# A change to a kernel

A Trainium2 kernel in Tile. Each change is traced through the code before it is run; then its result is given, and at the end why.

## The inputs

The reference program's inputs, by name, type and shape:

~~~text
x: float32 [2, 512, 128]
ctx_1024: float32 [2, 32, 128]
L0_attn_rms1_w: float32 [128]
L0_attn_rms2_w: float32 [128]
L0_attn_in_proj_w: float32 [128, 512]
L0_attn_conv_w: float32 [256, 1, 4]
L0_attn_conv_b: float32 [256]
L0_attn_x_proj_w: float32 [256, 96]
L0_attn_dt_proj_w: float32 [64, 256]
L0_attn_dt_proj_b: float32 [256]
L0_attn_A_log: float32 [256, 16]
L0_attn_D_skip: float32 [256]
L0_attn_out_proj_w: float32 [256, 128]
L0_attn_router_w: float32 [128, 8]
L0_attn_Wg: float32 [8, 128, 512]
L0_attn_Wu: float32 [8, 128, 512]
L0_attn_Wd: float32 [8, 512, 128]
L0_xattn_Wq: float32 [128, 128]
L0_xattn_Wkv: float32 [128, 256]
L0_xattn_Wo: float32 [128, 128]
L0_xattn_rel_bias: float32 [32, 16]
L0_ffn_Wqkv: float32 [6, 128, 3072]
L0_ffn_q_scale: float32 [6, 64]
L0_ffn_k_scale: float32 [6, 64]
L0_ffn_Wo: float32 [6, 1024, 128]
L0_ffn_ln_g: float32 [6, 128]
L0_ffn_ln_b: float32 [6, 128]
L0_ffn_W1: float32 [6, 128, 682]
L0_ffn_b1: float32 [6, 682]
L0_ffn_W2: float32 [6, 341, 128]
L0_ffn_b2: float32 [6, 128]
~~~

## The kernel

This version passes the check below.

~~~python
import math
from contextlib import ExitStack
import numpy as np
import concourse.bass as bass
import concourse.tile as tile
from concourse import mybir
from concourse.masks import make_identity
from concourse._compat import with_exitstack
F32 = mybir.dt.float32
BF16 = mybir.dt.bfloat16
AF = mybir.ActivationFunctionType
ALU = mybir.AluOpType
AX = mybir.AxisListType
PSUM = bass.MemoryType.PSUM
DRAM = bass.MemoryType.DRAM
B, S, D = 2, 512, 128
NT = B * S
P = 128
DI, NS, KC, DTR, NE, FF = 256, 16, 4, 64, 8, 512
XH, XK, NBUCKET, NREL = 16, 32, 32, 543
RELP = 640
DEPTH, H, DH, WIN = 6, 16, 64, 32
QK_SCALE = 8.0
INNER = H * DH
DFF = 341
FCH = [(0, 128), (128, 128), (256, 85)]
EPS = 1e-5
NEG = -1e30
C_RMS1, C_RMS2 = 0, 1
C_CONVW = 2
C_CONVB = C_CONVW + 8
C_DTB = C_CONVB + 2
C_DSKIP = C_DTB + 2
C_ALOG = C_DSKIP + 2
C_LNG = C_ALOG + 32
C_LNB = C_LNG + DEPTH
C_B1 = C_LNB + DEPTH
C_B2 = C_B1 + 6 * DEPTH
NCOL = C_B2 + DEPTH
K_MASK = 0
K_HOT = K_MASK + 1024
K_HM1 = K_HOT + 128
K_HM2 = K_HM1 + 16
K_LT = K_HM2 + 128
NCST = K_LT + 64
@with_exitstack
def decoder_kernel(ctx: ExitStack, tc: tile.TileContext, t: dict, out: bass.AP):
    nc = tc.nc
    mm, tr = nc.tensor.matmul, nc.tensor.transpose
    const = ctx.enter_context(tc.tile_pool(name="const", bufs=1))
    dram = ctx.enter_context(tc.tile_pool(name="scratch", bufs=1, space=DRAM))
    cols = const.tile([P, NCOL], F32, name="cols")
    nc.sync.dma_start(out=cols, in_=t["cols"])
    cst = const.tile([P, NCST], F32, name="cst")
    nc.sync.dma_start(out=cst, in_=t["cst"])
    ident = const.tile([P, P], F32, name="ident")
    make_identity(nc, ident)
    ones_inv = const.tile([P, P], F32, name="ones_inv")
    nc.gpsimd.memset(ones_inv, 1.0 / D)
    eps_c = const.tile([P, 1], F32, name="eps_c")
    nc.gpsimd.memset(eps_c, EPS)
    one_c = const.tile([P, 1], F32, name="one_c")
    nc.gpsimd.memset(one_c, 1.0)
    hot = const.tile([WIN, P], BF16, name="hot")
    nc.vector.tensor_copy(hot, cst[0:WIN, K_HOT : K_HOT + P])
    masks = const.tile([WIN, 2, S], BF16, name="masks")
    nc.vector.tensor_copy(masks, cst[0:WIN, K_MASK : K_MASK + 2 * S].rearrange("p (a s) -> p a s", a=2))
    def col(i, n=P):
        return cols[0:n, i : i + 1]
    xT = const.tile([P, NT], F32, name="xT")
    def bs(b):
        return slice(b * S, (b + 1) * S)
    def load_xT(xtok, ps):
        for b in range(B):
            pt = ps.tile([P, S], F32, tag="a", name=f"xt_{b}")
            for n in range(4):
                tr(pt[:, n * P : (n + 1) * P], xtok[:, 4 * b + n, :], ident)
            nc.vector.tensor_copy(xT[:, bs(b)], pt)
    def rms_T(src, wcol, dst, ps, tmp):
        for b in range(B):
            sq = tmp.tile([P, S], F32, tag="sq", name="rms_sq")
            nc.scalar.activation(sq, src[:, bs(b)], AF.Square)
            pm = ps.tile([P, S], F32, tag="a", name="rms_ps")
            mm(pm, ones_inv, sq, start=True, stop=True)
            sd = tmp.tile([P, S], F32, tag="sd", name="rms_sd")
            nc.scalar.activation(sd, pm, AF.Sqrt, bias=eps_c)
            nc.vector.reciprocal(sd, sd)
            nc.vector.scalar_tensor_tensor(
                dst[:, bs(b)], src[:, bs(b)], col(wcol), sd, ALU.mult, ALU.mult
            )
    def ln_T(src, dst, ps, tmp):
        pm = ps.tile([P, S], F32, tag="a", name="ln_mean")
        mm(pm, ones_inv, src, start=True, stop=True)
        xc = tmp.tile([P, S], F32, tag="xc", name="ln_xc")
        nc.vector.tensor_sub(xc, src, pm)
        sq = tmp.tile([P, S], F32, tag="sq", name="ln_sq")
        nc.scalar.activation(sq, xc, AF.Square)
        pv = ps.tile([P, S], F32, tag="a", name="ln_var")
        mm(pv, ones_inv, sq, start=True, stop=True)
        sd = tmp.tile([P, S], F32, tag="sd", name="ln_sd")
        nc.scalar.activation(sd, pv, AF.Sqrt, bias=eps_c)
        nc.vector.reciprocal(sd, sd)
        nc.vector.tensor_mul(dst, xc, sd)
    with tc.tile_pool(name="h1", bufs=1) as h1p, tc.tile_pool(name="moew", bufs=1) as wp:
        hT = h1p.tile([P, NT], F32, name="hT")
        xtok = wp.tile([P, NT // P, D], F32, name="xtok")
        nc.sync.dma_start(out=xtok, in_=t["x"].rearrange("b (n p) d -> p (b n) d", p=P))
        w_in = wp.tile([P, 2 * DI], F32, name="w_in")
        nc.sync.dma_start(out=w_in, in_=t["L0_attn_in_proj_w"])
        w_x = wp.tile([P, 2, DTR + 2 * NS], F32, name="w_x")
        nc.sync.dma_start(
            out=w_x, in_=t["L0_attn_x_proj_w"].rearrange("(c p) f -> p c f", p=P)
        )
        w_dt = wp.tile([DTR, DI], F32, name="w_dt")
        nc.sync.dma_start(out=w_dt, in_=t["L0_attn_dt_proj_w"])
        w_o = wp.tile([P, 2, D], F32, name="w_o")
        nc.sync.dma_start(
            out=w_o, in_=t["L0_attn_out_proj_w"].rearrange("(c p) f -> p c f", p=P)
        )
        w_r = wp.tile([P, NE], F32, name="w_r")
        nc.sync.dma_start(out=w_r, in_=t["L0_attn_router_w"])
        wg = wp.tile([P, NE, FF], F32, name="wg")
        wu = wp.tile([P, NE, FF], F32, name="wu")
        wd = wp.tile([P, NE, FF // P, D], F32, name="wd")
        for e in range(NE):
            nc.sync.dma_start(out=wg[:, e, :], in_=t["L0_attn_Wg"][e])
            nc.sync.dma_start(out=wu[:, e, :], in_=t["L0_attn_Wu"][e])
            nc.sync.dma_start(
                out=wd[:, e], in_=t["L0_attn_Wd"][e].rearrange("(c p) d -> p c d", p=P)
            )
        with ExitStack() as mctx:
            big = mctx.enter_context(tc.tile_pool(name="mbig", bufs=1))
            tmp = mctx.enter_context(tc.tile_pool(name="mtmp", bufs=2))
            psa = mctx.enter_context(tc.tile_pool(name="mpsa", bufs=2, space=PSUM))
            psb = mctx.enter_context(tc.tile_pool(name="mpsb", bufs=2, space=PSUM))
            psy = mctx.enter_context(tc.tile_pool(name="mpsy", bufs=2, space=PSUM))
            load_xT(xtok, psa)
            nT = big.tile([P, NT], F32, name="nT")
            rms_T(xT, C_RMS1, nT, psa, tmp)
            xpad = big.tile([P, 2, B, KC - 1 + S], F32, name="xpad")
            nc.gpsimd.memset(xpad[:, :, :, 0 : KC - 1], 0.0)
            sz = big.tile([P, 2, NT], F32, name="sz")
            xi = big.tile([P, 2, NT], F32, name="xi")
            dl = big.tile([P, 2, NT], F32, name="dl")
            dx = big.tile([P, 2, NT], F32, name="dx")
            acol = big.tile([P, 2 * NS], F32, name="acol")
            nc.scalar.activation(acol, cols[:, C_ALOG : C_ALOG + 2 * NS], AF.Exp)
            nc.vector.tensor_scalar_mul(acol, acol, -1.0)
            for c in range(4):
                for b in range(B):
                    pm = psa.tile([P, S], F32, tag="a", name="inproj")
                    mm(pm, w_in[:, c * P : (c + 1) * P], nT[:, bs(b)], start=True, stop=True)
                    if c < 2:
                        nc.vector.tensor_copy(xpad[:, c, b, KC - 1 :], pm)
                    else:
                        nc.scalar.activation(sz[:, c - 2, bs(b)], pm, AF.Silu)
            for hf in range(2):
                xo = xi[:, hf, :].rearrange("p (b s) -> p b s", b=B)
                w0 = C_CONVW + hf * KC
                nc.vector.tensor_scalar_mul(xo, xpad[:, hf, :, 0:S], col(w0))
                for k in range(1, KC):
                    nc.vector.scalar_tensor_tensor(
                        xo, xpad[:, hf, :, k : k + S], col(w0 + k), xo, ALU.mult, ALU.add
                    )
                nc.scalar.activation(
                    xi[:, hf, :], xi[:, hf, :], AF.Silu, bias=col(C_CONVB + hf)
                )
            bc = []
            for b in range(B):
                pd = psa.tile([P, S], F32, tag="a", name="dt_ps")
                for hf in range(2):
                    mm(pd[0:DTR], w_x[:, hf, 0:DTR], xi[:, hf, bs(b)], start=hf == 0, stop=hf == 1)
                dt = tmp.tile([DTR, S], F32, tag="dt", name="dt")
                nc.vector.tensor_copy(dt, pd[0:DTR])
                pb = psa.tile([P, S], F32, tag="a", name="bc_ps")
                for hf in range(2):
                    mm(pb[0 : 2 * NS], w_x[:, hf, DTR:], xi[:, hf, bs(b)], start=hf == 0, stop=hf == 1)
                bct = big.tile([2 * NS, S], F32, tag=f"bc{b}", name=f"bc{b}")
                nc.vector.tensor_copy(bct, pb[0 : 2 * NS])
                bc.append(bct)
                for hf in range(2):
                    pv = psa.tile([P, S], F32, tag="a", name="dl_ps")
                    mm(pv, w_dt[:, hf * P : (hf + 1) * P], dt, start=True, stop=True)
                    ea = tmp.tile([P, S], F32, tag="ea", name="sp_e")
                    nc.scalar.activation(ea, pv, AF.Abs, bias=col(C_DTB + hf))
                    nc.scalar.activation(ea, ea, AF.Exp, scale=-1.0)
                    la = tmp.tile([P, S], F32, tag="la", name="sp_l")
                    nc.scalar.activation(la, ea, AF.Ln, bias=one_c)
                    ra = tmp.tile([P, S], F32, tag="ra", name="sp_r")
                    nc.vector.tensor_scalar_add(ra, ea, 2.0)
                    nc.vector.reciprocal(ra, ra)
                    nc.vector.scalar_tensor_tensor(ra, ea, 2.0, ra, ALU.mult, ALU.mult)
                    nc.vector.tensor_max(la, la, ra)
                    dv = dl[:, hf, bs(b)]
                    nc.vector.tensor_scalar(
                        dv, pv, col(C_DTB + hf), 0.0, ALU.add, ALU.max
                    )
                    nc.gpsimd.tensor_add(dv, dv, la)
                    nc.gpsimd.tensor_mul(dx[:, hf, bs(b)], dv, xi[:, hf, bs(b)])
            for b in range(B):
                py = [
                    psy.tile([P, S], F32, tag="y", name=f"y_{b}_{hf}") for hf in range(2)
                ]
                for n in range(NS):
                    pb = psb.tile([P, S], F32, tag="bb", name="b_ps")
                    mm(pb, ident[0 : 2 * NS, n : n + 1].to_broadcast([2 * NS, P]), bc[b], start=True, stop=True)
                    pc = psb.tile([P, S], F32, tag="cb", name="c_ps")
                    mm(pc, ident[0 : 2 * NS, NS + n : NS + n + 1].to_broadcast([2 * NS, P]), bc[b], start=True, stop=True)
                    bb = tmp.tile([P, S], F32, tag="bbs", name="b_sb")
                    nc.scalar.copy(bb, pb)
                    for hf in range(2):
                        da = tmp.tile([P, S], F32, tag="da", name="da", bufs=3)
                        nc.scalar.activation(
                            da, dl[:, hf, bs(b)], AF.Exp,
                            scale=acol[:, hf * NS + n : hf * NS + n + 1],
                        )
                        db = tmp.tile([P, S], F32, tag="db", name="db", bufs=3)
                        nc.gpsimd.tensor_mul(db, dx[:, hf, bs(b)], bb)
                        hs = tmp.tile([P, S], F32, tag="hs", name="hs", bufs=3)
                        nc.vector.tensor_tensor_scan(hs, da, db, 0.0, ALU.mult, ALU.add)
                        nc.vector.tensor_mul(hs, hs, pc)
                        mm(py[hf], ident, hs, start=n == 0, stop=n == NS - 1)
                yg = tmp.tile([P, 2, S], F32, tag="yg", name="yg")
                for hf in range(2):
                    nc.vector.scalar_tensor_tensor(
                        yg[:, hf, :], xi[:, hf, bs(b)], col(C_DSKIP + hf), py[hf], ALU.mult, ALU.add
                    )
                    nc.gpsimd.tensor_mul(yg[:, hf, :], yg[:, hf, :], sz[:, hf, bs(b)])
                po = psa.tile([P, S], F32, tag="a", name="out_ps")
                for hf in range(2):
                    mm(po, w_o[:, hf, :], yg[:, hf, :], start=hf == 0, stop=hf == 1)
                nc.vector.tensor_add(hT[:, bs(b)], xT[:, bs(b)], po)
        with ExitStack() as mctx:
            big = mctx.enter_context(tc.tile_pool(name="ebig", bufs=1))
            tmp = mctx.enter_context(tc.tile_pool(name="etmp", bufs=2))
            psa = mctx.enter_context(tc.tile_pool(name="epsa", bufs=2, space=PSUM))
            psg = mctx.enter_context(tc.tile_pool(name="epsg", bufs=2, space=PSUM))
            nT = big.tile([P, NT], F32, name="n2T")
            rms_T(hT, C_RMS2, nT, psa, tmp)
            nc.gpsimd.tensor_add(hT, hT, xT)
            NTT = NT // P
            pr = psa.tile([P, NTT, NE], F32, tag="a", name="router_ps")
            for n in range(NTT):
                mm(pr[:, n, :], nT[:, n * P : (n + 1) * P], w_r, start=True, stop=True)
            lg = big.tile([P, NTT, NE], F32, name="lg")
            nc.vector.tensor_copy(lg, pr)
            other = lg.unsqueeze(2).to_broadcast([P, NTT, NE, NE])
            own = lg.unsqueeze(3).to_broadcast([P, NTT, NE, NE])
            gt = big.tile([P, NTT, NE, NE], F32, name="gt")
            eq = big.tile([P, NTT, NE, NE], F32, name="eq")
            nc.vector.tensor_tensor(gt, other, own, ALU.is_gt)
            nc.vector.tensor_tensor(eq, other, own, ALU.is_equal)
            lt = cst[:, K_LT : K_LT + 64].unsqueeze(1).to_broadcast([P, NTT, 64])
            eqv = eq.rearrange("p n e f -> p n (e f)")
            nc.vector.tensor_mul(eqv, eqv, lt)
            nc.vector.tensor_add(gt, gt, eq)
            keep = big.tile([P, NTT, NE], F32, name="keep")
            nc.vector.tensor_reduce(keep, gt, AX.X, ALU.add)
            nc.vector.tensor_scalar(keep, keep, 1.5, None, ALU.is_lt)
            mx = big.tile([P, NTT], F32, name="mx")
            nc.vector.tensor_reduce(mx, lg, AX.X, ALU.max)
            nc.vector.tensor_sub(lg, lg, mx.unsqueeze(2).to_broadcast([P, NTT, NE]))
            nc.scalar.activation(lg, lg, AF.Exp)
            sm = big.tile([P, NTT], F32, name="sm")
            nc.vector.tensor_reduce(sm, lg, AX.X, ALU.add)
            nc.vector.reciprocal(sm, sm)
            nc.vector.tensor_mul(lg, lg, sm.unsqueeze(2).to_broadcast([P, NTT, NE]))
            nc.vector.tensor_mul(keep, keep, lg)
            acc = big.tile([P, NTT, D], F32, name="acc")
            for e in range(NE):
                for b in range(B):
                    hid = tmp.tile([P, FF // P, S], F32, tag="hid", name="hid")
                    for c in range(FF // P):
                        pg = psg.tile([P, S], F32, tag="g", name="g_ps")
                        mm(pg, wg[:, e, c * P : (c + 1) * P], nT[:, bs(b)], start=True, stop=True)
                        pu = psg.tile([P, S], F32, tag="u", name="u_ps")
                        mm(pu, wu[:, e, c * P : (c + 1) * P], nT[:, bs(b)], start=True, stop=True)
                        sg = tmp.tile([P, S], F32, tag="sg", name="sg")
                        nc.scalar.activation(sg, pg, AF.Silu)
                        nc.vector.tensor_mul(hid[:, c, :], sg, pu)
                    pd = psg.tile([P, 4, D], F32, tag="d", name="d_ps")
                    for n in range(4):
                        for c in range(FF // P):
                            mm(
                                pd[:, n, :], hid[:, c, n * P : (n + 1) * P], wd[:, e, c, :],
                                start=c == 0, stop=c == FF // P - 1,
                            )
                    we = keep[:, 4 * b : 4 * b + 4, e : e + 1].to_broadcast([P, 4, D])
                    av = acc[:, 4 * b : 4 * b + 4, :]
                    if e == 0:
                        nc.vector.tensor_mul(av, pd, we)
                    else:
                        yw = tmp.tile([P, 4, D], F32, tag="yw", name="yw")
                        nc.vector.tensor_mul(yw, pd, we)
                        nc.gpsimd.tensor_add(av, av, yw)
            for b in range(B):
                pt = psa.tile([P, S], F32, tag="a", name="acc_t")
                for n in range(4):
                    tr(pt[:, n * P : (n + 1) * P], acc[:, 4 * b + n, :], ident)
                nc.vector.tensor_add(hT[:, bs(b)], hT[:, bs(b)], pt)
                ln_T(hT[:, bs(b)], xT[:, bs(b)], psa, tmp)
    lw = ctx.enter_context(tc.tile_pool(name="lw", bufs=2))
    rot = const.tile([P, 4, 4, DH], F32, name="rot")
    nc.sync.dma_start(out=rot, in_=t["rot"])
    def load_layer(i):
        wqkv = lw.tile([P, 3 * INNER], F32, tag="wqkv", name=f"wqkv_{i}")
        for j in range(3):
            sl = slice(j * INNER, (j + 1) * INNER)
            nc.sync.dma_start(out=wqkv[:, sl], in_=t["L0_ffn_Wqkv"][i][:, sl])
        wo = lw.tile([P, INNER // P, D], F32, tag="wo", name=f"wo_{i}")
        nc.sync.dma_start(out=wo, in_=t["L0_ffn_Wo"][i].rearrange("(c p) d -> p c d", p=P))
        w1 = lw.tile([P, 2 * DFF], F32, tag="w1", name=f"w1_{i}", bufs=1)
        nc.sync.dma_start(out=w1, in_=t["L0_ffn_W1"][i])
        w2 = lw.tile([P, 3, D], F32, tag="w2", name=f"w2_{i}", bufs=1)
        nc.sync.dma_start(
            out=w2[:, 0:2, :], in_=t["L0_ffn_W2"][i][0:256].rearrange("(c p) d -> p c d", p=P)
        )
        nc.sync.dma_start(out=w2[0 : DFF - 256, 2, :], in_=t["L0_ffn_W2"][i][256:DFF])
        qs = lw.tile([P, 4, DH], F32, tag="qs", name=f"qs_{i}", bufs=1)
        nc.sync.dma_start(out=qs, in_=t["qks"][i : i + 1].to_broadcast([P, 4, DH]))
        tab = lw.tile([P, 4, 4, DH], F32, tag="tab", name=f"tab_{i}")
        nc.gpsimd.tensor_mul(tab, rot, qs.unsqueeze(2).to_broadcast([P, 4, 4, DH]))
        return wqkv, wo, w1, w2, tab
    with ExitStack() as xctx:
        big = xctx.enter_context(tc.tile_pool(name="xbig", bufs=1))
        tmp = xctx.enter_context(tc.tile_pool(name="xtmp", bufs=2))
        psa = xctx.enter_context(tc.tile_pool(name="xpsa", bufs=4, space=PSUM))
        pst = xctx.enter_context(tc.tile_pool(name="xpst", bufs=1, space=PSUM))
        ctok = big.tile([B * XK, D], F32, name="ctok")
        nc.sync.dma_start(out=ctok, in_=t["ctx_1024"].rearrange("b k d -> (b k) d"))
        wq = big.tile([P, D], F32, name="xwq")
        nc.sync.dma_start(out=wq, in_=t["L0_xattn_Wq"])
        wkv = big.tile([P, 2 * D], F32, name="xwkv")
        nc.sync.dma_start(out=wkv, in_=t["L0_xattn_Wkv"])
        wo = big.tile([P, D], F32, name="xwo")
        nc.sync.dma_start(out=wo, in_=t["L0_xattn_Wo"])
        rb = big.tile([NBUCKET, XH], F32, name="rb")
        nc.sync.dma_start(out=rb, in_=t["L0_xattn_rel_bias"])
        oh = big.tile([NBUCKET, RELP], F32, name="oh")
        nc.sync.dma_start(out=oh, in_=t["onehot"])
        layer0 = load_layer(0)
        pb = psa.tile([P, RELP // P, XH], F32, tag="a", name="bias_ps")
        for j in range(RELP // P):
            mm(pb[:, j, :], oh[:, j * P : (j + 1) * P], rb, start=True, stop=True)
        brel = big.tile([P, RELP // P, XH], F32, name="brel")
        nc.vector.tensor_copy(brel, pb)
        bdram = dram.tile([RELP, XH], F32, name="bdram")
        nc.sync.dma_start(out=bdram.rearrange("(j p) h -> p j h", p=P), in_=brel)
        bias = big.tile([P, S // P, XK * XH], F32, name="bias")
        for st in range(S // P):
            src = bass.AP(
                tensor=bdram.tensor, offset=bdram.offset + st * P * XH, ap=[[XH, P], [1, XK * XH]]
            )
            nc.sync.dma_start(out=bias[:, st, :], in_=src)
        pc = psa.tile([P, B * XK], F32, tag="a", name="ctx_t")
        tr(pc, ctok, ident[0 : B * XK, 0 : B * XK])
        cT = big.tile([P, B * XK], F32, name="cT")
        nc.vector.tensor_copy(cT, pc)
        crep = big.tile([P, B * XK, XH], F32, name="crep")
        nc.gpsimd.tensor_copy(crep, cT.unsqueeze(2).to_broadcast([P, B * XK, XH]))
        pk = psa.tile([P, B * XK], F32, tag="a", name="k_ps")
        mm(pk, wkv[:, 0:D], cT, start=True, stop=True)
        kT = big.tile([P, B * XK], F32, name="xkT")
        nc.vector.tensor_copy(kT, pk)
        kblk = big.tile([P, B * XK, XH], F32, name="kblk")
        nc.vector.tensor_mul(
            kblk,
            kT.unsqueeze(2).to_broadcast([P, B * XK, XH]),
            cst[:, K_HM1 : K_HM1 + XH].unsqueeze(1).to_broadcast([P, B * XK, XH]),
        )
        vblk = big.tile([P, B, 4, D], F32, name="vblk")
        for b in range(B):
            pv = psa.tile([P, 4, D], F32, tag="a", name="v_ps")
            for c in range(4):
                lhs = crep[:, b * XK + 8 * c : b * XK + 8 * c + 8, :].rearrange("p k h -> p (k h)")
                mm(pv[:, c, :], lhs, wkv[:, D : 2 * D], start=True, stop=True)
            nc.vector.tensor_mul(
                vblk[:, b], pv,
                cst[:, K_HM2 : K_HM2 + P].unsqueeze(1).to_broadcast([P, 4, P]),
            )
        for b in range(B):
            pq = psa.tile([P, S], F32, tag="a", name="q_ps")
            mm(pq, wq, xT[:, bs(b)], start=True, stop=True)
            qT = tmp.tile([P, S], F32, tag="qT", name="xqT")
            nc.scalar.copy(qT, pq)
            pp = [pst.tile([P, S], F32, tag=f"t{c}", name=f"pt_{c}") for c in range(4)]
            for st in range(S // P):
                psc = psa.tile([P, XK * XH], F32, tag="a", name="sc_ps")
                mm(
                    psc, qT[:, st * P : (st + 1) * P],
                    kblk[:, b * XK : (b + 1) * XK, :].rearrange("p k h -> p (k h)"),
                    start=True, stop=True,
                )
                s = tmp.tile([P, XK, XH], F32, tag="s", name="xs")
                sf = s.rearrange("p k h -> p (k h)")
                sh = s.rearrange("p k h -> p h k")
                nc.vector.tensor_add(sf, bias[:, st, :], psc)
                m = tmp.tile([P, XH], F32, tag="m", name="xm")
                nc.vector.tensor_reduce(m, sh, AX.X, ALU.max)
                nc.gpsimd.tensor_sub(s, s, m.unsqueeze(1).to_broadcast([P, XK, XH]))
                nc.scalar.activation(sf, sf, AF.Exp)
                nc.vector.tensor_reduce(m, sh, AX.X, ALU.add)
                nc.vector.reciprocal(m, m)
                nc.gpsimd.tensor_mul(s, s, m.unsqueeze(1).to_broadcast([P, XK, XH]))
                for c in range(4):
                    tr(pp[c][:, st * P : (st + 1) * P], sf[:, c * P : (c + 1) * P], ident)
            pa = tmp.tile([P, 4, S], F32, tag="pa", name="xpa", bufs=1)
            for c in range(4):
                nc.scalar.copy(pa[:, c, :], pp[c])
            pav = psa.tile([P, S], F32, tag="a", name="av_ps")
            for c in range(4):
                mm(pav, vblk[:, b, c, :], pa[:, c, :], start=c == 0, stop=c == 3)
            oT = tmp.tile([P, S], F32, tag="oT", name="xoT")
            nc.scalar.copy(oT, pav)
            po = psa.tile([P, S], F32, tag="a", name="xo_ps")
            mm(po, wo, oT, start=True, stop=True)
            y = tmp.tile([P, S], F32, tag="y", name="xy")
            nc.vector.tensor_add(y, xT[:, bs(b)], po)
            ln_T(y, xT[:, bs(b)], psa, tmp)
    big = ctx.enter_context(tc.tile_pool(name="lbig", bufs=1))
    tmp = ctx.enter_context(tc.tile_pool(name="ltmp", bufs=2))
    ftmp = ctx.enter_context(tc.tile_pool(name="lftmp", bufs=1))
    psa = ctx.enter_context(tc.tile_pool(name="lpsa", bufs=2, space=PSUM))
    pss = ctx.enter_context(tc.tile_pool(name="lpss", bufs=1, space=PSUM))
    psb = ctx.enter_context(tc.tile_pool(name="lpsb", bufs=2, space=PSUM))
    NTB = S // P
    DV = DH + 1
    z = big.tile([P, B, S + 2], F32, name="z")
    nc.gpsimd.memset(z[:, :, 0:2], 0.0)
    za = big.tile([P, B, S + 2], F32, name="za")
    nc.gpsimd.memset(za[:, :, 0:2], 0.0)
    for b in range(B):
        nc.gpsimd.tensor_copy(z[0:64, b, 1 : 1 + S], xT[0:64, bs(b)])
        nc.gpsimd.tensor_copy(z[64:128, b, 2 : 2 + S], xT[64:128, bs(b)])
    va = [big.tile([P, H, DV], F32, name=f"va{j}") for j in range(4)]
    vb = [big.tile([P, H, DV], F32, name=f"vb{j}") for j in range(3)]
    for v in va + vb:
        nc.gpsimd.memset(v, 1.0)
    mhalf = const.tile([P, 1], F32, name="mhalf")
    nc.gpsimd.memset(mhalf, -0.5)
    def swap_halves(ap):
        return bass.AP(
            tensor=ap.tensor, offset=ap.offset + DH // 2,
            ap=[list(ap.ap[0]), [DH, H], [-(DH // 2), 2], [1, DH // 2]],
        )
    def rsqrt(dst, v, na, n):
        nc.gpsimd.tensor_tensor(dst, v, mhalf.to_broadcast([P, n]), ALU.pow)
        nc.gpsimd.tensor_mul(na, v, dst)
        nc.gpsimd.tensor_mul(na, na, dst)
        nc.gpsimd.tensor_scalar(na, na, -0.5, 1.5, ALU.mult, ALU.add)
        nc.gpsimd.tensor_mul(dst, dst, na)
    class Tile:
        def __init__(self, n, i, b, ti, layer, prev):
            self.n, self.i, self.b, self.ti, self.layer = n, i, b, ti, layer
            self.prev = prev if ti else None
        def begin(self):
            self.xb = z[:, self.b, 1 + P * self.ti : 1 + P * (self.ti + 1)]
            self.ss = tmp.tile([P, 2, H], F32, tag="ss", name="ss")
            self.rn = tmp.tile([P, 2, H], F32, tag="rn", name="rn")
            self.na = tmp.tile([P, 2, H], F32, tag="na", name="na")
            self.rot = []
        def project(self, qk):
            w, tab, ti = self.layer[0], self.layer[4], self.ti
            pa = psa.tile([P, INNER], F32, tag="a", name="qk_ps")
            for hf in range(2):
                w0 = qk * INNER + hf * S
                mm(pa[:, hf * S : (hf + 1) * S], self.xb, w[:, w0 : w0 + S], start=True, stop=True)
            sq = tmp.tile([P, INNER], F32, tag="t2", name="sq", bufs=3)
            nc.scalar.activation(sq, pa, AF.Square)
            t1 = tmp.tile([P, H, DH], F32, tag="t1", name="t1", bufs=5)
            t2 = tmp.tile([P, H, DH], F32, tag="t2", name="t2", bufs=3)
            pah = pa.rearrange("p (h d) -> p h d", d=DH)
            nc.vector.tensor_mul(t1, pah, tab[:, 2 * qk, ti, :].unsqueeze(1).to_broadcast([P, H, DH]))
            nc.vector.tensor_mul(
                t2.rearrange("p h (x d) -> p h x d", x=2), swap_halves(pah),
                tab[:, 2 * qk + 1, ti, :].rearrange("p (x d) -> p x d", x=2)
                .unsqueeze(1).to_broadcast([P, H, 2, DH // 2]),
            )
            nc.gpsimd.tensor_add(t1, t1, t2)
            nc.vector.tensor_reduce(
                self.ss[:, qk], sq.rearrange("p (h d) -> p h d", d=DH), AX.X, ALU.add
            )
            self.rot.append(t1)
        def values(self):
            w, n, ti = self.layer[0], self.n, self.ti
            pv = psa.tile([P, INNER], F32, tag="a", name="v_ps")
            for hf in range(2):
                w0 = 2 * INNER + hf * S
                mm(pv[:, hf * S : (hf + 1) * S], self.xb, w[:, w0 : w0 + S], start=True, stop=True)
            v = self.v = va[n % 4]
            nc.scalar.copy(v[:, :, 0:DH], pv.rearrange("p (h d) -> p h d", d=DH))
            v2 = self.v2 = vb[n % 3]
            if ti:
                nc.sync.dma_start(out=v2[0:WIN], in_=va[(n - 1) % 4][P - WIN : P])
            nc.sync.dma_start(out=v2[WIN:P], in_=v[0 : P - WIN])
        def norm(self):
            nc.gpsimd.tensor_scalar_max(self.ss, self.ss, 1e-24)
            flat = [t_.rearrange("p a h -> p (a h)") for t_ in (self.rn, self.ss, self.na)]
            rsqrt(*flat, 2 * H)
            for qk in range(2):
                nc.gpsimd.tensor_mul(
                    self.rot[qk], self.rot[qk],
                    self.rn[:, qk].unsqueeze(2).to_broadcast([P, H, DH]),
                )
        def flip_q(self):
            self.qT = tmp.tile([P, H // 2, P], F32, tag="qT", name="qT")
            flip(self.rot[0].rearrange("p h d -> p (h d)"), self.qT)
        def flip_k(self):
            kT = self.kT = tmp.tile([P, H // 2, WIN + P], F32, tag="kT", name="kT", bufs=3)
            if self.prev:
                nc.gpsimd.tensor_copy(kT[:, :, 0:WIN], self.prev.kT[:, :, P : P + WIN])
            else:
                nc.gpsimd.memset(kT[:, :, 0:WIN], 0.0)
            flip(self.rot[1].rearrange("p h d -> p (h d)"), kT[:, :, WIN:])
        def scores(self):
            qT, kT = self.qT, self.kT
            ps = pss.tile([P, 2, 4, 2, 64], F32, tag="s", name="sim")
            for par in range(2):
                mm(
                    ps[:, par].rearrange("p g s k -> p (g s k)"), hot,
                    masks[:, 1 if self.ti == par == 0 else 0, :],
                    start=True, stop=False, skip_group_check=True,
                )
            for hg in range(4):
                for slot in range(2):
                    for c in range(2):
                        for par in range(2):
                            for r in range(2):
                                j, w = 2 * c + (r ^ par), 2 * slot + par
                                mm(
                                    ps[32 * j : 32 * j + 32, par, hg, slot, :],
                                    qT[64 * r : 64 * r + 64, 2 * hg + c, WIN * w : WIN * (w + 1)],
                                    kT[64 * r : 64 * r + 64, 2 * hg + c, WIN * w : WIN * (w + 2)],
                                    start=False, stop=True, skip_group_check=True,
                                )
            p3 = ps.rearrange("p a g s k -> p (a g s) k")
            m = tmp.tile([P, 16], F32, tag="m", name="m")
            nc.vector.tensor_reduce(m, p3, AX.X, ALU.max)
            s = tmp.tile([P, 16, 64], F32, tag="s", name="s")
            nc.vector.tensor_sub(s, p3, m.unsqueeze(2).to_broadcast([P, 16, 64]))
            self.sf = s.rearrange("p x k -> p (x k)")
            nc.scalar.activation(self.sf, self.sf, AF.Exp)
        def flip_p(self):
            self.pT = tmp.tile([P, 8, P], F32, tag="pT", name="pT", bufs=1)
            flip(self.sf, self.pT)
        def attend(self):
            pT = self.pT
            po = [psa.tile([P, 2, S], F32, tag="a", name=f"av{hh}") for hh in range(2)]
            for g in range(2):
                for c in range(2):
                    for r in range(2):
                        for hh in range(2):
                            for w in range(4):
                                slot, par = divmod(w, 2)
                                hg, j, i = 2 * hh + g, 2 * c + (r ^ par), 2 * c + r
                                rows, at = slice(64 * slot, 64 * slot + 64), (w + 2 * hh) % 4
                                mm(
                                    po[hh][32 * at : 32 * at + 32, g, i * DV : (i + 1) * DV],
                                    pT[rows, 4 * par + hg, 32 * j : 32 * j + 32],
                                    (self.v if par else self.v2)[rows, 4 * hg + i, :],
                                    start=True, stop=True,
                                )
            o = self.o = tmp.tile([P, H, DH], F32, tag="o", name="o")
            for hh in range(2):
                pe = po[hh][:, :, 0 : 4 * DV].rearrange("p g (i e) -> p g i e", e=DV)
                rd = tmp.tile([P, 2, 4], F32, tag="rd", name="rd")
                nc.vector.reciprocal(rd, pe[:, :, :, DH])
                nc.vector.tensor_mul(
                    o[:, 8 * hh : 8 * hh + 8, :].rearrange("p (g i) d -> p g i d", g=2),
                    pe[:, :, :, 0:DH], rd.unsqueeze(3).to_broadcast([P, 2, 4, DH]),
                )
        def flip_o(self):
            if self.ti % 2:
                self.oT = self.prev.oT
            else:
                self.oT = tmp.tile([P, H // 2, 2 * P], F32, tag="oT", name="oT")
            dst = self.oT[:, :, (self.ti % 2) * P : (self.ti % 2 + 1) * P]
            of = self.o.rearrange("p h d -> p (h d)")
            for g in range(2):
                pt = psb.tile([P, 4, P], F32, tag="b", name="t_ps")
                for n in range(4):
                    tr(pt[:, n, :], of[:, (4 * g + n) * P : (4 * g + n + 1) * P], ident)
                if g == 0:
                    nc.scalar.copy(dst[:, 0:4, :], pt)
                else:
                    nc.scalar.copy(
                        dst[:, 4:8, :].rearrange("p c (x t) -> p c x t", x=2),
                        bass.AP(
                            tensor=pt.tensor, offset=pt.offset + 64,
                            ap=[list(pt.ap[0]), [P, 4], [-64, 2], [1, 64]],
                        ),
                    )
        def out(self):
            if self.ti % 2 == 0:
                return
            wo_l, b, t0 = self.layer[1], self.b, (self.ti - 1) * P
            po = psb.tile([P, 2 * P], F32, tag="b", name="wo_ps")
            for c in range(INNER // P):
                mm(po, wo_l[:, c, :], self.oT[:, c, :], start=c == 0, stop=c == INNER // P - 1)
            for h0, at in ((0, 1), (64, 2)):
                sl = (slice(h0, h0 + 64), b, slice(at + t0, at + t0 + 2 * P))
                nc.vector.tensor_add(za[sl], z[sl], po[h0 : h0 + 64])
    def flip(src, dst):
        for g in range(2):
            pt = psb.tile([P, 4, P], F32, tag="b", name="t_ps")
            for n in range(4):
                tr(pt[:, n, :], src[:, (4 * g + n) * P : (4 * g + n + 1) * P], ident)
            nc.scalar.copy(dst[:, 4 * g : 4 * g + 4, :], pt)
    def centre(dst, src):
        pm = psb.tile([P, S], F32, tag="b", name="ln_mean")
        mm(pm, ones_inv, src, start=True, stop=True)
        nc.vector.tensor_sub(dst, src, pm)
        sq = ftmp.tile([P, S], F32, tag="fsq", name="ln_sq")
        nc.scalar.activation(sq, dst, AF.Square)
        return sq
    def rstd(sq):
        pv = psb.tile([P, NTB], F32, tag="b", name="ln_var")
        for n in range(NTB):
            mm(pv[:, n : n + 1], sq[:, n * P : (n + 1) * P], ones_inv[:, 0:1], start=True, stop=True)
        ve = ftmp.tile([P, NTB], F32, tag="ve", name="ln_ve")
        nc.vector.tensor_scalar_add(ve, pv, EPS)
        rs = ftmp.tile([P, NTB], F32, tag="rs", name="ln_rs")
        nv = ftmp.tile([P, NTB], F32, tag="nv", name="ln_nv")
        rsqrt(rs, ve, nv, NTB)
        return rs
    def spread(rs):
        sd = psb.tile([P, S], F32, tag="b", name="ln_sd")
        for n in range(NTB):
            mm(sd[:, n * P : (n + 1) * P], rs[:, n : n + 1].to_broadcast([P, P]), ident, start=True, stop=True)
        return sd
    def ffn(i, b, layer):
        w1, w2 = layer[2:4]
        xc = ftmp.tile([P, S], F32, tag="xc", name="ln_xc")
        sq = centre(xc, za[:, b, 1 : 1 + S])
        yield
        rs = rstd(sq)
        yield
        nc.vector.scalar_tensor_tensor(xc, xc, col(C_LNG + i), spread(rs), ALU.mult, ALU.mult)
        nc.gpsimd.tensor_scalar_add(xc, xc, col(C_LNB + i))
        yield
        hid = ftmp.tile([P, 3, S], F32, tag="hid", name="fhid")
        for c, (f0, fs) in enumerate(FCH):
            pg = psb.tile([P, S], F32, tag="b", name="fg_ps")
            mm(pg[0:fs], w1[:, DFF + f0 : DFF + f0 + fs], xc, start=True, stop=True)
            pa = psb.tile([P, S], F32, tag="b", name="fa_ps")
            mm(pa[0:fs], w1[:, f0 : f0 + fs], xc, start=True, stop=True)
            ge = ftmp.tile([P, S], F32, tag="ge", name="ge", bufs=2)
            nc.scalar.activation(ge[0:fs], pg[0:fs], AF.Gelu, bias=col(C_B1 + 6 * i + 3 + c, fs))
            nc.vector.scalar_tensor_tensor(
                hid[0:fs, c, :], pa[0:fs], col(C_B1 + 6 * i + c, fs), ge[0:fs], ALU.add, ALU.mult
            )
            if c < 2:
                yield
        yield
        po = psb.tile([P, S], F32, tag="b", name="fo_ps")
        for c, (f0, fs) in enumerate(FCH):
            mm(po, w2[0:fs, c, :], hid[0:fs, c, :], start=c == 0, stop=c == 2)
        for h0, at in ((0, 1), (64, 2)):
            sl = (slice(h0, h0 + 64), b, slice(at, at + S))
            nc.vector.scalar_tensor_tensor(
                z[sl], po[h0 : h0 + 64], cols[h0 : h0 + 64, C_B2 + i : C_B2 + i + 1], za[sl],
                ALU.add, ALU.add,
            )
        yield
    layers = {0: layer0}
    tiles = []
    for i in range(DEPTH):
        for b in range(B):
            for ti in range(NTB):
                tiles.append((len(tiles), i, b, ti))
    live = {}
    feed = []
    def step_ffn():
        if feed:
            if next(feed[0], 0) == 0:
                feed.pop(0)
                step_ffn()
    for s in range(len(tiles) + 2):
        na, nb, nc_ = s, s - 1, s - 2
        A = B_ = C = None
        if na < len(tiles):
            n, i, b, ti = tiles[na]
            if (b, ti) == (0, 0) and i + 1 < DEPTH:
                layers[i + 1] = load_layer(i + 1)
            A = live[na] = Tile(n, i, b, ti, layers[i], live.get(na - 1))
            A.begin()
        if 0 <= nb < len(tiles):
            B_ = live[nb]
        if nc_ >= 0:
            C = live.pop(nc_)
        if C:
            C.flip_p()
        if B_:
            B_.flip_q()
        step_ffn()
        if C:
            C.attend()
        if B_:
            B_.flip_k()
        if A:
            A.project(0)
        if B_:
            B_.scores()
        step_ffn()
        if A:
            A.project(1)
            A.norm()
        if C:
            C.flip_o()
        step_ffn()
        if A:
            A.values()
        if C:
            C.out()
            if C.ti == NTB - 1:
                feed.append(ffn(C.i, C.b, C.layer))
        step_ffn()
    while feed:
        step_ffn()
    for b in range(B):
        y = ftmp.tile([P, S], F32, tag="xc", name="fin")
        for h0, at in ((0, 1), (64, 2)):
            nc.vector.tensor_add(
                y[h0 : h0 + 64], xT[h0 : h0 + 64, bs(b)], z[h0 : h0 + 64, b, at : at + S]
            )
        sd = spread(rstd(centre(y, y)))
        nc.vector.tensor_mul(y, y, sd)
        pt = psb.tile([P, 4, D], F32, tag="b", name="fin_t")
        for n in range(4):
            tr(pt[:, n, :], y[:, n * P : (n + 1) * P], ident)
        yo = ftmp.tile([P, 4, D], F32, tag="ge", name="yo", bufs=2)
        nc.vector.tensor_copy(yo, pt)
        nc.sync.dma_start(out=out[b].rearrange("(n p) d -> p n d", p=P), in_=yo)
def _rot():
    f = np.float32
    half = np.arange(0, DH, 2).astype(f)
    inv_freq = (f(1.0) / f(10000.0) ** (half / f(DH))).astype(f)
    pos = np.arange(S).astype(f)
    freqs = (pos[:, None] * inv_freq[None, :]).astype(f)
    base = ((half + f(0.4 * DH)) / f(1.4 * DH)).astype(f)
    power = ((pos - f(S // 2)) / f(WIN // 2)).astype(f)
    scale = (base[None, :] ** power[:, None]).astype(f)
    cos, sin = np.cos(freqs), np.sin(freqs)
    inv = f(1.0) / scale
    out = np.zeros((4, S, DH), f)
    for j, v in enumerate((cos * scale, sin * scale, cos * inv, sin * inv)):
        lo = -v if j % 2 else v
        out[j] = np.concatenate([lo, v], 1) * (QK_SCALE if j < 2 else 1.0)
    return np.ascontiguousarray(out.reshape(4, 4, P, DH).transpose(2, 0, 1, 3))
def _cst():
    c = np.zeros((P, NCST), np.float32)
    p = np.arange(P)
    q, key = np.arange(WIN), np.arange(64)
    off = q[:, None] + WIN - key[None, :]
    m = np.where((off < 0) | (off > WIN), NEG, 0.0)
    m = np.broadcast_to(m[:, None, None, None, :], (WIN, 2, 4, 2, 64)).copy()
    m[:, 1, :, 0, :WIN] = NEG
    c[:WIN, K_MASK : K_MASK + 1024] = m.reshape(WIN, 1024)
    c[:WIN, K_HOT : K_HOT + P] = q[:, None] == (p % WIN)[None, :]
    c[p, K_HM1 + p // 8] = 1.0
    c[:, K_HM2 : K_HM2 + P] = (p[:, None] % XH) == (p[None, :] // 8)
    e = np.arange(NE)
    c[:, K_LT : K_LT + 64] = (e[None, :] < e[:, None]).reshape(1, 64)
    return c
def _onehot():
    rel = 31 - np.arange(NREL)
    n, exact = NBUCKET // 2, NBUCKET // 4
    dist = np.abs(rel)
    f = np.float32
    big = np.log(np.maximum(dist, 1).astype(f) / f(exact)) / f(np.log(128 / exact)) * f(n - exact)
    big = np.minimum(exact + big.astype(np.int32), n - 1)
    bucket = (rel > 0) * n + np.where(dist < exact, dist, big)
    out = np.zeros((NBUCKET, RELP), np.float32)
    out[bucket, np.arange(NREL)] = 1.0
    return out
def _cols(a):
    c = np.zeros((P, NCOL), np.float32)
    c[:, C_RMS1] = a["L0_attn_rms1_w"]
    c[:, C_RMS2] = a["L0_attn_rms2_w"]
    for hf in range(2):
        sl = slice(hf * P, (hf + 1) * P)
        c[:, C_CONVW + hf * KC : C_CONVW + (hf + 1) * KC] = a["L0_attn_conv_w"][sl, 0, :]
        c[:, C_CONVB + hf] = a["L0_attn_conv_b"][sl]
        c[:, C_DTB + hf] = a["L0_attn_dt_proj_b"][sl]
        c[:, C_DSKIP + hf] = a["L0_attn_D_skip"][sl]
        c[:, C_ALOG + hf * NS : C_ALOG + (hf + 1) * NS] = a["L0_attn_A_log"][sl]
    for i in range(DEPTH):
        c[:, C_LNG + i] = a["L0_ffn_ln_g"][i]
        c[:, C_LNB + i] = a["L0_ffn_ln_b"][i]
        c[:, C_B2 + i] = a["L0_ffn_b2"][i]
        for g in range(2):
            for k, (f0, fs) in enumerate(FCH):
                c[:fs, C_B1 + 6 * i + 3 * g + k] = a["L0_ffn_b1"][i, g * DFF + f0 : g * DFF + f0 + fs]
    return c
def _qks(a):
    swap = np.concatenate([np.arange(32, 64), np.arange(0, 32)])
    q, k = a["L0_ffn_q_scale"], a["L0_ffn_k_scale"]
    return np.stack([q, q[:, swap], k, k[:, swap]], 1).astype(np.float32)
_INS = [
    "x", "L0_attn_in_proj_w", "L0_attn_x_proj_w", "L0_attn_dt_proj_w", "L0_attn_out_proj_w",
    "L0_attn_router_w", "L0_attn_Wg", "L0_attn_Wu", "L0_attn_Wd",
    "L0_xattn_Wq", "L0_xattn_Wkv", "L0_xattn_Wo", "L0_xattn_rel_bias",
    "L0_ffn_Wqkv", "L0_ffn_Wo", "L0_ffn_W1", "L0_ffn_W2",
]
def kernel(**inputs):
    import concourse.bacc as _bacc
    from concourse.bass_utils import run_bass_kernel_spmd as _run
    a = {k: np.asarray(v) for k, v in inputs.items()}
    given = {name: a[name] for name in _INS}
    given["ctx_1024"] = a["ctx_1024"][:, ::-1, :]
    given["cols"] = _cols(a)
    given["cst"] = _cst()
    given["rot"] = _rot()
    given["qks"] = _qks(a)
    given["onehot"] = _onehot()
    nc = _bacc.Bacc("TRN2", target_bir_lowering=False, num_devices=1)
    arrays, args = {}, {}
    for name, v in given.items():
        v = np.ascontiguousarray(v)
        arrays[f"in_{name}_dram"] = v
        args[name] = nc.dram_tensor(
            f"in_{name}_dram", v.shape, mybir.dt.from_np(v.dtype), kind="ExternalInput"
        ).ap()
    out = nc.dram_tensor("out_0_dram", (B, S, D), F32, kind="ExternalOutput").ap()
    with tile.TileContext(nc) as tc:
        decoder_kernel(tc, args, out)
    r = _run(nc, [arrays], core_ids=[0])
    return r.results[0]["out_0_dram"]
~~~

## The check

Each version is built for the chip and then run in the instruction-level simulator with its race detector on. The run must end, and the outputs must be finite and agree with the reference within bounds. A version can fail by a data race, a semaphore race, a deadlock, NaN or inf, wrong values, a read of memory that it has not written, or a refusal by the build. The simulator fills memory that was never written with NaN and refuses most reads of bytes that still belong to an earlier tile. Tile gives a tile its slot at its first write; tiles of one tag take their slots in the order in which the code first writes them, while other ready work may be reordered; a deadlock over slots is found when the kernel is built.

## Change 1, to the kernel above

~~~diff
--- before.py
+++ after.py
@@ -436,19 +436,24 @@
     vb = [big.tile([P, H, DV], F32, name=f"vb{j}") for j in range(3)]
     for v in va + vb:
         nc.gpsimd.memset(v, 1.0)
-    mhalf = const.tile([P, 1], F32, name="mhalf")
-    nc.gpsimd.memset(mhalf, -0.5)
     def swap_halves(ap):
         return bass.AP(
             tensor=ap.tensor, offset=ap.offset + DH // 2,
             ap=[list(ap.ap[0]), [DH, H], [-(DH // 2), 2], [1, DH // 2]],
         )
-    def rsqrt(dst, v, na, n):
-        nc.gpsimd.tensor_tensor(dst, v, mhalf.to_broadcast([P, n]), ALU.pow)
+    tiny = const.tile([P, 2], F32, name="tiny")
+    nc.gpsimd.memset(tiny[:, 0:1], -1e-24)
+    nc.gpsimd.memset(tiny[:, 1:2], 1e-24)
+    def rsqrt(dst, v, src, na, bias):
+        nc.scalar.activation(dst, src, AF.Ln, bias=bias)
+        nc.scalar.activation(dst, dst, AF.Exp, scale=-0.5)
         nc.gpsimd.tensor_mul(na, v, dst)
         nc.gpsimd.tensor_mul(na, na, dst)
         nc.gpsimd.tensor_scalar(na, na, -0.5, 1.5, ALU.mult, ALU.add)
         nc.gpsimd.tensor_mul(dst, dst, na)
+    def exp_ln_table():
+        tc.keep_in_program_order(nc.scalar.preload_act_table_set("natural_log_exp_and_others"))
+    exp_ln_table()
     class Tile:
         def __init__(self, n, i, b, ti, layer, prev):
             self.n, self.i, self.b, self.ti, self.layer = n, i, b, ti, layer
@@ -457,30 +462,37 @@
             self.xb = z[:, self.b, 1 + P * self.ti : 1 + P * (self.ti + 1)]
             self.ss = tmp.tile([P, 2, H], F32, tag="ss", name="ss")
             self.rn = tmp.tile([P, 2, H], F32, tag="rn", name="rn")
+            self.sc = tmp.tile([P, 2, H], F32, tag="sc", name="sc")
             self.na = tmp.tile([P, 2, H], F32, tag="na", name="na")
-            self.rot = []
+            self.raw, self.sq, self.rot = [], [], []
         def project(self, qk):
-            w, tab, ti = self.layer[0], self.layer[4], self.ti
+            w = self.layer[0]
             pa = psa.tile([P, INNER], F32, tag="a", name="qk_ps")
             for hf in range(2):
                 w0 = qk * INNER + hf * S
                 mm(pa[:, hf * S : (hf + 1) * S], self.xb, w[:, w0 : w0 + S], start=True, stop=True)
-            sq = tmp.tile([P, INNER], F32, tag="t2", name="sq", bufs=3)
-            nc.scalar.activation(sq, pa, AF.Square)
+            self.raw.append(pa)
+        def square(self, qk):
+            sq = tmp.tile([P, H, DH], F32, tag="t2", name="sq", bufs=4)
+            nc.scalar.activation(sq.rearrange("p h d -> p (h d)"), self.raw[qk], AF.Square)
+            self.sq.append(sq)
+        def rotate(self, qk):
+            tab, ti, pa = self.layer[4], self.ti, self.raw[qk]
             t1 = tmp.tile([P, H, DH], F32, tag="t1", name="t1", bufs=5)
-            t2 = tmp.tile([P, H, DH], F32, tag="t2", name="t2", bufs=3)
-            pah = pa.rearrange("p (h d) -> p h d", d=DH)
-            nc.vector.tensor_mul(t1, pah, tab[:, 2 * qk, ti, :].unsqueeze(1).to_broadcast([P, H, DH]))
+            t2 = tmp.tile([P, H, DH], F32, tag="t2", name="t2", bufs=4)
             nc.vector.tensor_mul(
-                t2.rearrange("p h (x d) -> p h x d", x=2), swap_halves(pah),
+                t1, pa.rearrange("p (h d) -> p h d", d=DH),
+                tab[:, 2 * qk, ti, :].unsqueeze(1).to_broadcast([P, H, DH]),
+            )
+            nc.vector.tensor_mul(
+                t2.rearrange("p h (x d) -> p h x d", x=2), swap_halves(pa),
                 tab[:, 2 * qk + 1, ti, :].rearrange("p (x d) -> p x d", x=2)
                 .unsqueeze(1).to_broadcast([P, H, 2, DH // 2]),
             )
             nc.gpsimd.tensor_add(t1, t1, t2)
-            nc.vector.tensor_reduce(
-                self.ss[:, qk], sq.rearrange("p (h d) -> p h d", d=DH), AX.X, ALU.add
-            )
             self.rot.append(t1)
+        def sums(self, qk):
+            nc.vector.tensor_reduce(self.ss[:, qk], self.sq[qk], AX.X, ALU.add)
         def values(self):
             w, n, ti = self.layer[0], self.n, self.ti
             pv = psa.tile([P, INNER], F32, tag="a", name="v_ps")
@@ -494,9 +506,9 @@
                 nc.sync.dma_start(out=v2[0:WIN], in_=va[(n - 1) % 4][P - WIN : P])
             nc.sync.dma_start(out=v2[WIN:P], in_=v[0 : P - WIN])
         def norm(self):
+            nc.scalar.activation(self.sc, self.ss, AF.Relu, bias=tiny[:, 0:1])
             nc.gpsimd.tensor_scalar_max(self.ss, self.ss, 1e-24)
-            flat = [t_.rearrange("p a h -> p (a h)") for t_ in (self.rn, self.ss, self.na)]
-            rsqrt(*flat, 2 * H)
+            rsqrt(self.rn, self.ss, self.sc, self.na, tiny[:, 1:2])
             for qk in range(2):
                 nc.gpsimd.tensor_mul(
                     self.rot[qk], self.rot[qk],
@@ -533,12 +545,15 @@
                                     kT[64 * r : 64 * r + 64, 2 * hg + c, WIN * w : WIN * (w + 2)],
                                     start=False, stop=True, skip_group_check=True,
                                 )
-            p3 = ps.rearrange("p a g s k -> p (a g s) k")
+            self.ps = ps
+        def softmax(self):
+            p3 = self.ps.rearrange("p a g s k -> p (a g s) k")
             m = tmp.tile([P, 16], F32, tag="m", name="m")
             nc.vector.tensor_reduce(m, p3, AX.X, ALU.max)
-            s = tmp.tile([P, 16, 64], F32, tag="s", name="s")
+            s = tmp.tile([P, 16, 64], F32, tag="s", name="s", bufs=1)
             nc.vector.tensor_sub(s, p3, m.unsqueeze(2).to_broadcast([P, 16, 64]))
             self.sf = s.rearrange("p x k -> p (x k)")
+        def expo(self):
             nc.scalar.activation(self.sf, self.sf, AF.Exp)
         def flip_p(self):
             self.pT = tmp.tile([P, 8, P], F32, tag="pT", name="pT", bufs=1)
@@ -560,7 +575,10 @@
                                     (self.v if par else self.v2)[rows, 4 * hg + i, :],
                                     start=True, stop=True,
                                 )
-            o = self.o = tmp.tile([P, H, DH], F32, tag="o", name="o")
+            self.po = po
+        def weigh(self):
+            po = self.po
+            o = self.o = tmp.tile([P, H, DH], F32, tag="o", name="o", bufs=1)
             for hh in range(2):
                 pe = po[hh][:, :, 0 : 4 * DV].rearrange("p g (i e) -> p g i e", e=DV)
                 rd = tmp.tile([P, 2, 4], F32, tag="rd", name="rd")
@@ -618,10 +636,10 @@
         for n in range(NTB):
             mm(pv[:, n : n + 1], sq[:, n * P : (n + 1) * P], ones_inv[:, 0:1], start=True, stop=True)
         ve = ftmp.tile([P, NTB], F32, tag="ve", name="ln_ve")
-        nc.vector.tensor_scalar_add(ve, pv, EPS)
+        nc.scalar.activation(ve, pv, AF.Identity, bias=eps_c)
         rs = ftmp.tile([P, NTB], F32, tag="rs", name="ln_rs")
         nv = ftmp.tile([P, NTB], F32, tag="nv", name="ln_nv")
-        rsqrt(rs, ve, nv, NTB)
+        rsqrt(rs, ve, ve, nv, 0.0)
         return rs
     def spread(rs):
         sd = psb.tile([P, S], F32, tag="b", name="ln_sd")
@@ -649,8 +667,7 @@
             nc.vector.scalar_tensor_tensor(
                 hid[0:fs, c, :], pa[0:fs], col(C_B1 + 6 * i + c, fs), ge[0:fs], ALU.add, ALU.mult
             )
-            if c < 2:
-                yield
+        exp_ln_table()
         yield
         po = psb.tile([P, S], F32, tag="b", name="fo_ps")
         for c, (f0, fs) in enumerate(FCH):
@@ -671,10 +688,8 @@
     live = {}
     feed = []
     def step_ffn():
-        if feed:
-            if next(feed[0], 0) == 0:
-                feed.pop(0)
-                step_ffn()
+        if feed and next(feed[0], 0) == 0:
+            feed.pop(0)
     for s in range(len(tiles) + 2):
         na, nb, nc_ = s, s - 1, s - 2
         A = B_ = C = None
@@ -689,32 +704,43 @@
         if nc_ >= 0:
             C = live.pop(nc_)
         if C:
-            C.flip_p()
+            C.attend()
+            C.weigh()
         if B_:
             B_.flip_q()
-        step_ffn()
-        if C:
-            C.attend()
+        if A:
+            A.project(0)
+            A.square(0)
         if B_:
             B_.flip_k()
+        step_ffn()
         if A:
-            A.project(0)
+            A.rotate(0)
         if B_:
             B_.scores()
-        step_ffn()
+            B_.softmax()
         if A:
             A.project(1)
-            A.norm()
         if C:
             C.flip_o()
+        if B_:
+            B_.expo()
+        if A:
+            A.square(1)
+            A.rotate(1)
+            A.values()
+            A.sums(0)
+            A.sums(1)
         step_ffn()
-        if A:
-            A.values()
         if C:
             C.out()
             if C.ti == NTB - 1:
                 feed.append(ffn(C.i, C.b, C.layer))
-        step_ffn()
+                next(feed[0])
+        if A:
+            A.norm()
+        if B_:
+            B_.flip_p()
     while feed:
         step_ffn()
     for b in range(B):
~~~

### Trace

1. Hunks in order.
- `mhalf` goes; `tiny` [P,2] arrives in `const`. `rsqrt` now takes `dst, v, src, na, bias` and uses Ln then Exp on ScalarE. `exp_ln_table()` is added and called once.
- `begin` adds tag `sc` and the lists `raw`, `sq`. `project` is split into `project`, `square`, `rotate`, `sums`. Tag `t2` goes from 3 to 4 slots.
- `norm` adds a Relu into `sc`.
- `scores` is split into `scores`, `softmax`, `expo`; tag `s` goes to 1 slot. `attend` is split off from `weigh`; tag `o` goes to 1 slot.
- `rstd` uses Identity with `eps_c`. `ffn` loses the inner yields and calls `exp_ln_table()`. `step_ffn` no longer recurses.
- The main loop is reordered: `flip_p` moves to the end of the previous step, and two `step_ffn` calls remain per step plus one direct `next`.

2. Names. `mhalf` was read only by the old `rsqrt`; no later line names it. Both columns of `tiny` are memset before any read, `[:, 0:1]` to -1e-24 and `[:, 1:2]` to 1e-24. Both calls of `rsqrt` pass five arguments: `rsqrt(self.rn, self.ss, self.sc, self.na, tiny[:, 1:2])` and `rsqrt(rs, ve, ve, nv, 0.0)`. The signature agrees.

3. Values of the new `rsqrt`. With ss = 100, `sc` is 100, Ln gives 4.605, Exp at scale -0.5 gives 0.1, and one Newton step (1.5 - 0.5·v·dst²) removes most of the table error. With ss = 0, Relu(-1e-24) = 0, Ln(0 + 1e-24) = -55.3, Exp(27.6) = 1e12; v is 1e-24 after the max, so v·dst² = 1 and the result stays finite. Could the in-place max reach `ss` before the Relu reads it? The Relu is traced first and Tile tracks the write after read; even the other order would give 0 or ss. In `rstd`, `ve` = var + 1e-5 is positive, so Ln is finite.

4. Operands. Identity reads `pv` in PSUM and writes `ve` in SBUF, with a [P,1] bias; ScalarE may read PSUM. The GpSimd operations in `rsqrt` touch only `v`, `dst`, `na`, all SBUF. `swap_halves(pa)` now gets the tile and not the rearranged view; it uses only `ap.tensor`, `ap.offset` and `ap.ap[0]`, and the passing line with `pt.tensor`, `pt.offset`, `pt.ap[0]` shows that a tile carries these. Same partition entry, same offset. `sq` is [P,16,64]; the activation writes a 1024-wide view, and `sums` reduces X into `ss[:, qk]`, [P,16]. Shapes agree.

5. PSUM. `psa` has 2 slots of 4 KiB, four banks; `pss` two banks; `psb` two. That is eight, as before. First writes in tag `a` per step: av0, av1, qk0, qk1, v. At s = 2: `C.attend()` fills both slots and `C.weigh()` reads both. `A.project(0)` takes a freed one; `square(0)` and `rotate(0)` read it. `project(1)` takes the other. `values` needs qk0's slot, whose last reader `rotate(0)` is traced earlier. The next `attend` needs qk1 and v, last read by `rotate(1)` and the ScalarE copy. Never does a write need a reader that is traced later, so no cycle closes here.

6. Tag `t2`: sq0, t2_0, sq1, t2_1 occupy four slots before `sums(0)`. Would three have jammed? Yes, since sq0 is read only after t2_1 is written; `bufs=4` on both lines is what is needed. Next step's sq0 needs one free slot, and the last readers of all four tiles, `sums(0)` included, are already traced.

7. Single-slot tags. `s`: written in `softmax` at step s, read by `flip_p` at the end of s, rewritten at s+1. `o`: written in `weigh`, read in `flip_o` in the same step. `pT`: `B_.flip_p()` at step 1 writes tile 0's; at step 2 that tile is C and `attend` reads it before the next `flip_p`. Last: tile 47 is B_ at s = 48 and C at s = 49, inside `range(50)`. `t1` holds rot of two tiles at most, four of five slots.

8. V buffers. At step s `attend` reads `va[(s-2)%4]` and `vb[(s-2)%3]`; `values` writes `va[s%4]` and `vb[s%3]`, then the DMA reads `va[(s-1)%4]`. These indices are distinct, and the ones column of `va` is untouched.

9. Does the slower feed still write `z` before the next layer reads it? For (i=0, b=0), the last tile is n = 3, so C.ti = 3 at s = 5. `feed.append` and `next(feed[0])` run `centre` there. s = 6: rstd, spread. s = 7: hid with all three chunks, then the output into `z`. Tile 8, layer 1 with b = 0, projects at s = 8. It is exactly in time. For b = 1: 9, 10, 11, and tile 12 projects at 12.
Is `feed[0]` really the new generator? The old one reaches its end at the first `step_ffn` of s = 8 and is popped; the next append is at s = 9. `None == 0` is false, so yields do not pop. The final one is appended at s = 49 and the `while feed` loop drains it.

10. `psb` in `ffn`: per chunk pg and pa take both slots; Gelu and the multiply release them before the next pg. `ge` has two slots. None is held over a yield, so `flip_*` tiles interleave safely.

11. Weights. `w1` has one slot, and `load_layer(i+1)` at step 8i is traced before the reads of `w1_i` at 8i+7 and 8i+11. The yield count puts the `hid` reads at s0+2, as the old count put the last chunk there. `w1_1` waits for step 11 and is needed at 15. The load sits on the Sync queue and nothing on ScalarE precedes it in need.

12. `exp_ln_table()`. The set name is the one that the Trainium skill gives as holding exp and ln together, and it says that cheap functions are in every set. Gelu is in another set; a compiler pass puts a load before every activation needing one, by the same pages. Could pinning in program order close a cycle? ScalarE work in traced order was feasible in steps 5 to 10, so an order restricted to that engine adds none. What `keep_in_program_order` pins beyond that is not printed; were it every engine, the `w1` load of step 11 would be caught. No line shows that, and the skill does not say.

13. Space. Growth: `t2` +4 KiB and `sc` 256 B; `tiny` replaces `mhalf`. Shrinkage: `s` and `o` each -4 KiB. The net is smaller.

14. Weighing. Nothing found fails on the printed lines. The riskiest new access is layer i+1's read of `z` after the thinned feed, closed by the single `yield` after `exp_ln_table()`, which puts the write at step 8i+4b+7, one before the read. The remaining doubt is the unseen ordering helper, where a build refusal or deadlock could come. The forecast is a pass.

Verdict before the run: it passes the check (chance of passing: 82 in 100).

### Result

The version passed the check. It also gave the right result on a Trainium2 chip.

## Why change 1 passed

A near version produced NaN or inf:

~~~text
NonfiniteError: rn_6000 has 448 nonfinite elements, 0.341796875%
~~~

From that version to this one (the hunks that bear on the fault; 6 others are left out):

~~~diff
--- before.py
+++ after.py
@@ -437,6 +437,4 @@
     for v in va + vb:
         nc.gpsimd.memset(v, 1.0)
-    mhalf = const.tile([P, 1], F32, name="mhalf")
-    nc.gpsimd.memset(mhalf, -0.5)
     def swap_halves(ap):
         return bass.AP(
@@ -444,10 +442,17 @@
             ap=[list(ap.ap[0]), [DH, H], [-(DH // 2), 2], [1, DH // 2]],
         )
-    def rsqrt(dst, v, na, n):
-        nc.gpsimd.tensor_tensor(dst, v, mhalf.to_broadcast([P, n]), ALU.mult)
+    tiny = const.tile([P, 2], F32, name="tiny")
+    nc.gpsimd.memset(tiny[:, 0:1], -1e-24)
+    nc.gpsimd.memset(tiny[:, 1:2], 1e-24)
+    def rsqrt(dst, v, src, na, bias):
+        nc.scalar.activation(dst, src, AF.Ln, bias=bias)
+        nc.scalar.activation(dst, dst, AF.Exp, scale=-0.5)
         nc.gpsimd.tensor_mul(na, v, dst)
         nc.gpsimd.tensor_mul(na, na, dst)
         nc.gpsimd.tensor_scalar(na, na, -0.5, 1.5, ALU.mult, ALU.add)
         nc.gpsimd.tensor_mul(dst, dst, na)
+    def exp_ln_table():
+        tc.keep_in_program_order(nc.scalar.preload_act_table_set("natural_log_exp_and_others"))
+    exp_ln_table()
     class Tile:
         def __init__(self, n, i, b, ti, layer, prev):
@@ -495,7 +507,7 @@
             nc.sync.dma_start(out=v2[WIN:P], in_=v[0 : P - WIN])
         def norm(self):
+            nc.scalar.activation(self.sc, self.ss, AF.Relu, bias=tiny[:, 0:1])
             nc.gpsimd.tensor_scalar_max(self.ss, self.ss, 1e-24)
-            flat = [t_.rearrange("p a h -> p (a h)") for t_ in (self.rn, self.ss, self.na)]
-            rsqrt(*flat, 2 * H)
+            rsqrt(self.rn, self.ss, self.sc, self.na, tiny[:, 1:2])
             for qk in range(2):
                 nc.gpsimd.tensor_mul(
@@ -619,8 +637,8 @@
             mm(pv[:, n : n + 1], sq[:, n * P : (n + 1) * P], ones_inv[:, 0:1], start=True, stop=True)
         ve = ftmp.tile([P, NTB], F32, tag="ve", name="ln_ve")
-        nc.vector.tensor_scalar_add(ve, pv, EPS)
+        nc.scalar.activation(ve, pv, AF.Identity, bias=eps_c)
         rs = ftmp.tile([P, NTB], F32, tag="rs", name="ln_rs")
         nv = ftmp.tile([P, NTB], F32, tag="nv", name="ln_nv")
-        rsqrt(rs, ve, nv, NTB)
+        rsqrt(rs, ve, ve, nv, 0.0)
         return rs
     def spread(rs):
~~~

The new `rsqrt` could most easily have broken at its start value, because its last four lines only refine one. `nc.scalar.activation(dst, src, AF.Ln, bias=bias)` followed by `AF.Exp, scale=-0.5` gives v to the power -1/2. For `norm`, `AF.Relu` with -1e-24 and then Ln's bias 1e-24 keep the logarithm off zero.

The near version kept the same refinement but began with `nc.gpsimd.tensor_tensor(dst, v, mhalf.to_broadcast([P, n]), ALU.mult)`, which gives -0.5·v. At v = 100 the start is -50, `na` becomes 100·2500 = 250000, the factor is -124998.5 and the result about 6.25 million instead of 0.1. For large v the result grows as v⁴/16, so fp32 overflows near v = 8.6e9. `rstd` calls the same function, so growth through the layers is the likely route there.

The message names `rn`. 448 at 0.341796875% implies 131072 values, which is 128·16·64: likely `self.rn` read as a broadcast by the multiply in `norm`, so 448/64 = 7 distinct entries.

The rule is arithmetic from the code. The earlier passing kernel was protected by `ALU.pow`.

The slower feed also holds: layer 0 with b = 0 writes `z` at step 7, and tile 8 reads it at step 8.

The trace in hindsight. Step 3 decided it, and step 9 closed the feed timing correctly.

Step 6 is false in "Would three have jammed? Yes": `t2_0` has its last reader, `nc.gpsimd.tensor_add(t1, t1, t2)`, inside `rotate(0)`, so a slot can be free before `t2_1`; three slots were not run.

Step 11 is false in "nothing on ScalarE precedes it in need": the `w1_1` load waits for matmuls on `xc`, which depend on Square, Identity, Ln and Exp.

Step 12 rested on the unprinted `keep_in_program_order`. The pass settles that the build accepts it without deadlock, and the stated chip run covers its result there.

To carry over. When a reciprocal square root is rebuilt from a start value and one Newton step, put a number through the start value first, since the refinement amplifies a wrong one; when yields are removed, recount the step at which the output is written against its first reader.
